# A change to a kernel

A Trainium2 kernel in Tile. Each change is traced through the code before it is run; then its result is given, and at the end why.

## The inputs

The reference program's inputs, by name, type and shape:

~~~text
x: float32 [4, 256, 256]
ctx_1024: float32 [4, 4096, 256]
L0_xattn_Wq: float32 [256, 256]
L0_xattn_bq: float32 [256]
L0_xattn_Wk: float32 [256, 256]
L0_xattn_bk: float32 [256]
L0_xattn_Wv: float32 [256, 256]
L0_xattn_bv: float32 [256]
L0_xattn_Wh: float32 [256, 256]
L0_xattn_bh: float32 [256]
L0_attn_Wqkv: float32 [256, 768]
L0_attn_bqkv: float32 [768]
L0_attn_Wout: float32 [256, 256]
L0_attn_bout: float32 [256]
L0_attn_omega: float32 [2, 16, 16, 32]
L0_attn_quad_nodes: float32 [2]
L0_attn_quad_weights: float32 [2]
L0_ffn_w_gate: int32 [768, 256]
L0_ffn_w_up: int32 [768, 256]
L0_ffn_w_down: int32 [256, 768]
~~~

## The kernel

This version passes the check below.

~~~python
import itertools
import math
from contextlib import ExitStack
import numpy as np
import concourse.bass as bass
import concourse.tile as tile
from concourse import mybir
from concourse._compat import with_exitstack
from concourse.masks import make_identity
F32 = mybir.dt.float32
I32 = mybir.dt.int32
AF = mybir.ActivationFunctionType
ALU = mybir.AluOpType
AX = mybir.AxisListType
PSUM = bass.MemoryType.PSUM
ET = mybir.EngineType
P = 128
B, T, D = 4, 256, 256
S = 4096
H, HD = 16, 16
KC = D // P
NT = B * T // P
NQ = H // 4
CH = 512
NCH = S // CH
KT = CH // P
VW = H * (HD + 1) + 16
VP = 8 * (HD + 1) + 16
R, M = 2, 32
HID = 768
NH = HID // P
LN_EPS = 1e-5
@with_exitstack
def perceiver_layer(
    ctx: ExitStack, tc: tile.TileContext,
    x, ctxT, wqP, bqP, wkP, bkP, wvP, bvP, whT, bh,
    wqkv, bqkv, wout, bout, omega, nodes, weights, w_gate, w_up, w_down,
    out,
):
    nc = tc.nc
    const = ctx.enter_context(tc.tile_pool(name="const", bufs=1))
    def load(src, shape, name, dtype=F32, queue=None, pool=const):
        t = pool.tile(shape, dtype, tag=name, name=name)
        (queue or nc.scalar).dma_start(out=t, in_=src)
        return t
    xr = const.tile([P, NT, D], F32, tag="xr", name="xr")
    def load_x(b):
        nc.sync.dma_start(
            out=xr[:, 2 * b : 2 * b + 2, :],
            in_=x[b * T : (b + 1) * T, :].rearrange("(t p) d -> p t d", p=P),
        )
    load_x(0)
    eps = const.tile([P, 1], F32, tag="eps", name="eps")
    nc.gpsimd.memset(eps, LN_EPS)
    ident = const.tile([P, P], F32, tag="ident", name="ident")
    make_identity(nc, ident)
    wq_sb = const.tile([P, KC, NQ * P], F32, tag="wq_sb", name="wq_sb")
    bq_sb = const.tile([P, NQ], F32, tag="bq_sb", name="bq_sb")
    bk_sb, bqu_sb = (const.tile([P, KC], F32, tag=name, name=name) for name in ("bk_sb", "bqu_sb"))
    def load_queries():
        for to, src, queue in ((bk_sb, bkP, nc.scalar), (bqu_sb, bqP, nc.gpsimd)):
            for q in range(NQ):
                queue.dma_start(
                    out=to[64 * (q % 2) : 64 * (q % 2) + 64, q // 2 : q // 2 + 1],
                    in_=src.rearrange("(j r) q -> j r q", r=32)[:, 1 : 1 + HD, q : q + 1],
                )
        nc.scalar.dma_start(out=wq_sb, in_=wqP)
        nc.scalar.dma_start(out=bq_sb, in_=bqP)
    bvT = const.tile([P, H], F32, tag="bvT", name="bvT")
    def load_rest():
        q = nc.sync
        for r in range(P // HD):
            q.dma_start(
                out=bvT[r * HD : (r + 1) * HD, :],
                in_=bvP[: H * (HD + 1)].rearrange("(h e) -> e h", e=HD + 1)[:HD],
            )
        return (
            bvT,
            load(whT, [P, KC, D], "wh_sb", queue=q),
            load(bh.partition_broadcast(P), [P, D], "bh_sb", queue=q),
            load(wqkv, [P, KC, 3 * D], "wqkv_sb", queue=q),
            load(bqkv.partition_broadcast(P), [P, 3 * D], "bqkv_sb", queue=q),
            load(omega, [P, 2, P], "om_sb", queue=q),
            load(nodes, [P, 1], "nod", queue=q),
            load(weights, [P, 1], "wei", queue=q),
            load(wout, [P, KC, D], "wout_sb", queue=q),
            load(bout.partition_broadcast(P), [P, D], "bout_sb", queue=q),
            load(nodes[:, 0].partition_broadcast(P), [P, P], "nod_row", queue=q),
        )
    def layernorm(z, tiles, vector):
        n = len(tiles)
        mv = lnp.tile([P, n, 2], F32, tag="ln_mv", name="ln_mv")
        rs, ms = (lnp.tile([P, n], F32, tag=name, name=name) for name in ("ln_rs", "ln_ms"))
        def stats():
            for i, t in enumerate(tiles):
                st = lnp.tile([P, 6], F32, tag="ln_st", name="ln_st")
                nc.vector.bn_stats(st, xr[:, t, :])
                nc.vector.bn_aggr(mv[:, i, :], st)
        def root():
            nc.scalar.activation(rs, mv[:, :, 1], AF.Sqrt, bias=eps)
        def scaled():
            nc.vector.reciprocal(rs, rs)
            if not vector:
                nc.vector.scalar_tensor_tensor(ms, mv[:, :, 0], -1.0, rs, ALU.mult, ALU.mult)
            for i, t in enumerate(tiles):
                if vector:
                    nc.vector.tensor_scalar(
                        z(t), xr[:, t, :], mv[:, i, 0:1], rs[:, i : i + 1], ALU.subtract, ALU.mult
                    )
                else:
                    nc.scalar.activation(
                        z(t), xr[:, t, :], AF.Identity, bias=ms[:, i : i + 1], scale=rs[:, i : i + 1]
                    )
        return stats, root, scaled
    def inverse_root(v):
        y = lnp.tile(list(v.shape), F32, tag=f"ir_y{v.shape[1]}", name="ir_y")
        t = lnp.tile(list(v.shape), F32, tag=f"ir_t{v.shape[1]}", name="ir_t")
        def first():
            nc.vector.tensor_scalar(y.bitcast(I32), v.bitcast(I32), 1, None, ALU.arith_shift_right)
            nc.vector.tensor_scalar(y.bitcast(I32), y.bitcast(I32), -1, 0x5F3759DF, ALU.mult, ALU.add)
        def better():
            nc.vector.tensor_tensor(t, y, y, ALU.mult)
            nc.vector.scalar_tensor_tensor(t, t, -0.5, v, ALU.mult, ALU.mult)
            nc.vector.scalar_tensor_tensor(y, t, 1.5, y, ALU.add, ALU.mult)
        return y, [first, better, better, better]
    def normalised(z, tiles):
        n = len(tiles)
        mv = lnp.tile([P, n, 2], F32, tag="ln_mv", name="ln_mv")
        for i, t in enumerate(tiles):
            st = lnp.tile([P, 6], F32, tag="ln_st", name="ln_st")
            nc.vector.bn_stats(st, xr[:, t, :])
            nc.vector.bn_aggr(mv[:, i, :], st)
        v = lnp.tile([P, n], F32, tag="ln_v", name="ln_v")
        nc.vector.tensor_scalar(v, mv[:, :, 1], LN_EPS, None, ALU.add)
        rs, pieces = inverse_root(v)
        for piece in pieces:
            piece()
        for i, t in enumerate(tiles):
            nc.vector.tensor_scalar(
                z(t), xr[:, t, :], mv[:, i, 0:1], rs[:, i : i + 1], ALU.subtract, ALU.mult
            )
    def product4(out, lhsT, rhs, **flags):
        for j in range(4):
            js = slice(32 * j, 32 * j + 32)
            nc.tensor.matmul(out[js], lhsT=lhsT[:, js], rhs=rhs, **flags)
    keep = ctx.enter_context(tc.tile_pool(name="keep", bufs=1))
    qT = qkT = keep.tile([P, NQ, B * T], F32, tag="qT", name="qT")
    kts = [keep.tile([P, S], F32, tag=f"kt{i}", name="kt") for i in range(3)]
    qk = [kts[1][:, t * 2 * D : (t + 1) * 2 * D] for t in range(NT)]
    wff = keep.tile([P, 3 * KC * HID], F32, tag="wff", name="wff")
    nrm = keep.tile([P, NT, 2 * H], F32, tag="nrm", name="nrm")
    va = keep.tile([P, NT, VW], F32, tag="va", name="va")
    top, low, shift, fac = (
        keep.tile([P, 1], F32, tag=name, name=name) for name in ("top", "low", "shift", "fac")
    )
    lnp = ctx.enter_context(tc.tile_pool(name="lnp", bufs=2))
    dram = ctx.enter_context(tc.tile_pool(name="dram", bufs=2, space=bass.MemoryType.DRAM))
    psum = ctx.enter_context(tc.tile_pool(name="psum", bufs=8, space=PSUM))
    def bank(shape, name):
        return psum.tile(shape, F32, tag="b", name=name)
    rest = []
    def causal_in(b, norm_late=None):
        tiles = (2 * b, 2 * b + 1)
        z = lnp.tile([P, 2, D], F32, tag="z1", name="z1", bufs=4)
        got = []
        def norm():
            (norm_late or normalised)(lambda t: z[:, t % 2, :], tiles)
            for t in tiles:
                nc.gpsimd.tensor_tensor(xr[:, t, :], xr[:, t, :], rest[9], ALU.add)
        def turn():
            zT = lnp.tile([P, KC, T], F32, tag="zT1", name="zT1")
            got.append(zT)
            ps = bank([P, KC, 2, P], "tr1")
            for i in range(2):
                for k in range(KC):
                    nc.tensor.transpose(ps[:, k, i, :], z[:, i, k * P : (k + 1) * P], ident)
            (nc.scalar.copy if norm_late else nc.vector.tensor_copy)(zT.rearrange("p k (i t) -> p k i t", t=P), ps)
        sqs = {}
        def queries_keys(i):
            t, zT = tiles[i], got[0]
            ps = bank([P, 2 * D], "pqk")
            for k in range(KC):
                product4(
                    ps, zT[:, k, i * P : (i + 1) * P], rest[3][:, k, : 2 * D],
                    start=k == 0, stop=k == KC - 1,
                )
            nc.vector.tensor_tensor(qk[t], ps, rest[4][:, : 2 * D], ALU.add)
            sqs[i] = lnp.tile([P, 2 * D], F32, tag="sq", name="sq")
            nc.gpsimd.tensor_tensor(sqs[i], qk[t], qk[t], ALU.mult)
        def squares(i):
            nc.vector.tensor_reduce(
                nrm[:, tiles[i], :], sqs[i].rearrange("p (h d) -> p h d", d=HD), AX.X, ALU.add
            )
        def values():
            zT = got[0]
            ps = bank([P, 2, D], "pv1")
            for i in range(2):
                for k in range(KC):
                    product4(
                        ps[:, i, :], zT[:, k, i * P : (i + 1) * P], rest[3][:, k, 2 * D :],
                        start=k == 0, stop=k == KC - 1,
                    )
            for i in range(2):
                nc.vector.tensor_tensor(
                    va[:, tiles[i], : H * (HD + 1)].rearrange("p (h e) -> p h e", e=HD + 1)[:, :, :HD],
                    ps[:, i, :].rearrange("p (h d) -> p h d", d=HD),
                    rest[4][:, 2 * D :].rearrange("p (h d) -> p h d", d=HD), ALU.add,
                )
        return norm, turn, queries_keys, squares, values, z
    def normed_pieces(tiles):
        some = nrm[:, tiles[0] : tiles[-1] + 1, :].rearrange("p t h -> p (t h)")
        made = []
        def clipped():
            nc.vector.tensor_scalar(some, some, 1e-24, None, ALU.max)
            y, (first, *others) = inverse_root(some)
            made.extend([*others, lambda: nc.vector.tensor_copy(some, y)])
            first()
        return [clipped] + 4 * [lambda: made.pop(0)()]
    def qk_normed(t):
        to = qk[t].rearrange("p (h d) -> p h d", d=HD)
        nc.vector.tensor_tensor(to, to, nrm[:, t, :].unsqueeze(2).to_broadcast([P, 2 * H, HD]), ALU.mult)
    def qk_turned(t):
        ps = bank([P, 4, P], "tr_qk")
        for k in range(4):
            nc.tensor.transpose(ps[:, k, :], qk[t][:, k * P : (k + 1) * P], ident)
        (nc.scalar.copy if t >= NT - 2 else nc.vector.tensor_copy)(qkT[:, :, t * P : (t + 1) * P], ps)
    def feature(n, part):
        i = 2 * (n % 4) + part
        return kts[2 if n % 8 < 4 else 0][:, i * 2 * T : (i + 1) * 2 * T]
    def features(n):
        b, q = divmod(n, NQ)
        cs = slice(b * T, (b + 1) * T)
        pfs = [bank([P, 2, T], "pf") for _ in range(4)]
        for s in range(2):
            for i, pf in enumerate(pfs):
                rows = slice(32 * i, 32 * i + 32)
                nc.tensor.matmul(
                    pf[:, s, :], lhsT=rest[5][rows, q // 2, :], rhs=qkT[rows, 2 * s + q // 2, cs],
                    start=True, stop=True,
                )
        for i, pf in enumerate(pfs):
            f = feature(n + i // 2, i % 2)
            nc.vector.tensor_scalar(f, pf.rearrange("p s t -> p (s t)"), low, top, ALU.max, ALU.min)
            nc.scalar.activation(f, f, AF.Exp, bias=shift)
            nc.gpsimd.tensor_scalar(f[:, T:], f[:, T:], fac, 1.0, ALU.mult, ALU.mult)
    got, place = [], {}
    def attend(n, scalar=True):
        b, q = divmod(n, NQ)
        ats = []
        def scores():
            for part in range(2):
                f = feature(n, part)
                qf, kf = f[:, :T], f[:, T:]
                pas = [bank([P, 3, P], "pa") for _ in range(2)]
                for j, pa in enumerate(pas):
                    rows = slice(64 * j, 64 * j + 64)
                    nc.tensor.matmul(
                        pa[:, 0:2, :], lhsT=kf[rows, :P], rhs=qf[rows, :], start=True, stop=True
                    )
                for j, pa in enumerate(pas):
                    rows = slice(64 * j, 64 * j + 64)
                    nc.tensor.matmul(
                        pa[:, 2, :], lhsT=kf[rows, P:], rhs=qf[rows, P:], start=True, stop=True
                    )
                for pa in pas:
                    at = place["at"]()
                    if part == 0 and scalar:
                        nc.scalar.copy(at, pa)
                        nc.gpsimd.affine_select(
                            out=at[:, 0:3:2, :], in_=at[:, 0:3:2, :], compare_op=ALU.is_ge, fill=0.0, base=0,
                            pattern=[[0, 2], [1, P]], channel_multiplier=-1,
                        )
                    else:
                        nc.vector.tensor_tensor(at, pa, place["mask"], ALU.mult)
                    ats.append(at)
        def values():
            po = bank([P, T], "po")
            for i in range(2):
                for j, at in enumerate(ats):
                    c0 = (4 * q + j) * (HD + 1)
                    rhs = at[:, 2, :] if i else at[:, 0:2, :]
                    nc.tensor.matmul(
                        po[32 * j : 32 * j + 32, i * P : T], lhsT=va[:, 2 * b + i, c0 : c0 + 32], rhs=rhs,
                        start=i == 0, stop=i == 1,
                    )
            if scalar:
                oT = place["avT"]()
                nc.scalar.copy(oT, po)
            else:
                oT = lnp.tile([P, T], F32, tag="avT4", name="avT4", bufs=1)
                nc.vector.tensor_copy(oT, po)
            got.append(oT)
        def divide():
            pt = bank([P, 2, 8, 32], "pt_o")
            for m, oT in enumerate(got):
                for i in range(2):
                    nc.tensor.transpose(
                        pt[:, i, 4 * m : 4 * m + 4].rearrange("p j r -> p (j r)"), oT[:, i * P : (i + 1) * P], ident
                    )
            got.clear()
            den = lnp.tile([P, 2, 8], F32, tag="den", name="den")
            nc.vector.tensor_scalar(den, pt[:, :, :, HD], 1e-6, None, ALU.max)
            nc.vector.reciprocal(den, den)
            nc.vector.tensor_tensor(
                place["att"](b)[:, :, 64 * q - 64 : 64 * q + 64].rearrange("p t (j d) -> p t j d", d=HD),
                pt[:, :, :, :HD], den.unsqueeze(3).to_broadcast([P, 2, 8, HD]), ALU.mult,
            )
        return scores, values, divide
    def output(b):
        tiles = (2 * b, 2 * b + 1)
        oTs = []
        def turn():
            for t in tiles:
                oT = place["oT"]()
                ps = bank([P, KC, P], "tr_o")
                for k in range(KC):
                    nc.tensor.transpose(ps[:, k, :], place["att"](b)[:, t % 2, k * P : (k + 1) * P], ident)
                nc.scalar.copy(oT, ps)
                oTs.append(oT)
        def project():
            for t, oT in zip(tiles, oTs):
                py = bank([P, D], "py")
                for k in range(KC):
                    nc.tensor.matmul(py, lhsT=oT[:, k, :], rhs=rest[8][:, k, :], start=k == 0, stop=k == KC - 1)
                nc.vector.tensor_tensor(xr[:, t, :], py, xr[:, t, :], ALU.add)
        return turn, project
    wg, wu, wd = ws = [
        wff[:, i * KC * HID : (i + 1) * KC * HID].rearrange("p (n m) -> p n m", m=m)
        for i, m in enumerate((HID, HID, D))
    ]
    def weight_half(n):
        i, half = divmod(n, 2)
        w = ws[i].shape[1] // 2
        return i, ws[i][:, half * w : half * w + w, :], slice(half * w, half * w + w)
    def weight_load(n):
        i, to, part = weight_half(n)
        nc.sync.dma_start(out=to.bitcast(I32), in_=(w_gate, w_up, w_down)[i][:, part, :])
    def weight(n):
        i, to, _ = weight_half(n)
        nc.gpsimd.tensor_scalar(to, to.bitcast(I32), (1.0, 0.5, 1.0)[i] / 127.0, 1.0, ALU.mult, ALU.mult)
    def masks(mask):
        nc.gpsimd.memset(mask, 1.0)
        for i in (0, 2):
            nc.gpsimd.affine_select(
                out=mask[:, i, :], in_=mask[:, i, :], compare_op=ALU.is_ge, fill=0.0, base=0,
                pattern=[[1, P]], channel_multiplier=-1,
            )
        place["mask"] = mask
    def start_causal():
        zs = [causal_in(b) for b in range(B - 1)]
        n = 2 * (B - 1)
        mv = lnp.tile([P, n, 2], F32, tag="ln_mv6", name="ln_mv6", bufs=1)
        vs = [lnp.tile([P, m], F32, tag=f"ln_v{m}", name="ln_v", bufs=1) for m in (4, 2)]
        (rs0, roots0), (rs1, roots1) = [inverse_root(v) for v in vs]
        s2 = lnp.tile([P, R], F32, tag="s2", name="s2", bufs=1)
        rs2, roots2 = inverse_root(s2)
        def constants():
            nc.gpsimd.memset(va, 1.0)
            nc.vector.tensor_scalar(top, rest[6], 20.0, None, ALU.add)
            nc.vector.tensor_scalar(low, rest[6], -20.0, None, ALU.add)
            nc.vector.tensor_scalar(shift, rest[6], -1.0, None, ALU.mult)
            nc.vector.tensor_scalar(fac, rest[7], 0.0, 1.0 / M, ALU.max, ALU.mult)
            nc.vector.tensor_scalar(s2, rest[10][:, : R * M : M], 0.0, 2.0, ALU.max, ALU.mult)
        def scaled():
            nc.vector.tensor_tensor(s2, s2, rs2, ALU.mult)
            om = rest[5].rearrange("p k (r m) -> p (k r) m", m=M)
            for i in range(4):
                to = om[:, R * i : R * i + R, :]
                nc.vector.tensor_tensor(to, to, s2.unsqueeze(2).to_broadcast([P, R, M]), ALU.mult)
        def stats(t):
            st = lnp.tile([P, 6], F32, tag="ln_st", name="ln_st")
            nc.vector.bn_stats(st, xr[:, t, :])
            nc.vector.bn_aggr(mv[:, t, :], st)
            nc.vector.tensor_scalar(vs[t // 4][:, t % 4 : t % 4 + 1], mv[:, t, 1:2], LN_EPS, None, ALU.add)
        def normal(t):
            r = (rs0, rs1)[t // 4][:, t % 4 : t % 4 + 1]
            nc.vector.tensor_scalar(
                zs[t // 2][5][:, t % 2, :], xr[:, t, :], mv[:, t, 0:1], r, ALU.subtract, ALU.mult
            )
            nc.gpsimd.tensor_tensor(xr[:, t, :], xr[:, t, :], rest[9], ALU.add)
        (_, turn0, qk0, sq0, v0, _), (_, turn1, qk1, sq1, v1, _), (_, turn2, qk2, sq2, v2, _) = zs
        def call(f, *args):
            return lambda: f(*args)
        steps, step4 = [attend(n) for n in range(NQ)], attend(NQ, False)
        turn_o, project_o = output(0)
        z0 = lnp.tile([P, 2, D], F32, tag="z1", name="z1", bufs=4)
        plan = {
            -60: [constants], -59: roots2[:1], -58: roots2[1:2], -57: roots2[2:3], -56: roots2[3:], -55: [scaled],
            -54: [call(stats, 0)], -53: [call(stats, 1)], -52: [call(stats, 2)], -51: [call(stats, 3)],
            -50: roots0[:1], -49: roots0[1:2], -48: roots0[2:3], -47: roots0[3:],
            -46: [call(normal, 0)], -45: [call(normal, 1)], -44: [call(normal, 2)], -43: [call(normal, 3)],
            -34: [call(stats, 4)], -33: [call(stats, 5)],
            -32: roots1[:1], -31: roots1[1:2], -30: roots1[2:3], -29: roots1[3:],
            -28: [call(normal, 4)], -27: [call(normal, 5)],
            -26: [turn0], -25: [call(qk0, 0)], -24: [call(qk0, 1)], -23: [v0, call(sq0, 0)],
            -22: [turn1, call(sq0, 1)], -21: [call(qk1, 0)], -20: [call(qk1, 1)],
            -19: [v1, call(sq1, 0)], -18: [turn2, call(sq1, 1)], -17: [call(qk2, 0)], -16: [call(qk2, 1)],
            -15: [v2, call(sq2, 0)], -14: [call(sq2, 1)],
            -13: [call(qk_normed, 0)], -12: [call(qk_normed, 1)],
            -11: [call(qk_turned, 0)], -10: [call(qk_turned, 1)],
            -7: [call(weight_load, n) for n in range(6)],
            -4: [call(weight, 0)],
            -3: [call(features, 0)],
            -2: [call(weight, 1)],
            -1: [steps[0][0], call(weight, 2)],
            0: [steps[0][1], steps[1][0]],
            1: [call(features, 2)],
            2: [steps[1][1], call(weight, 3), call(qk_normed, 2)],
            3: [steps[1][2], steps[2][0]],
            4: [steps[2][1], steps[3][0]],
            5: [call(weight, 4), call(qk_normed, 3)],
            6: [steps[3][1], call(qk_turned, 2), call(qk_turned, 3)],
            7: [steps[3][2], call(weight, 5)],
            8: [turn_o, call(qk_normed, 4)],
            9: [call(features, 4)],
            10: [project_o],
            11: [call(normalised, lambda t: z0[:, t, :], (0, 1)), call(qk_turned, 4)],
            12: [call(qk_normed, 5)],
            13: [step4[0]],
            14: [call(qk_turned, 5)],
            15: [step4[1]],
        }
        for b, at in enumerate((-18, -11, -3)):
            for i, piece in enumerate(normed_pieces((2 * b, 2 * b + 1))):
                plan.setdefault(at + i, []).append(piece)
        return plan, z0
    finish, z0 = cross_attention(
        tc, xr, load_x, load_queries, load_rest, ctxT, wq_sb, bq_sb, bqu_sb, wkP, bk_sb, wvP, eps, ident, layernorm, product4,
        qT, kts, lnp, dram, bank, rest, start_causal, wff, place, masks)
    late = ctx.enter_context(tc.tile_pool(name="late", bufs=1))
    work = ctx.enter_context(tc.tile_pool(name="work", bufs=2))
    masks(late.tile([P, 3, P], F32, tag="mask", name="mask"))
    att = late.tile([P, NT, D], F32, tag="att", name="att")
    spare = late.tile([P, 1], F32, tag="spare", name="spare")
    place["att"] = lambda b: att[:, 2 * b : 2 * b + 2, :]
    place["at"] = lambda: work.tile([P, 3, P], F32, tag="at", name="at", bufs=8)
    place["avT"] = lambda: work.tile([P, T], F32, tag="avT", name="avT", bufs=3)
    place["oT"] = lambda: work.tile([P, KC, P], F32, tag="oT", name="oT")
    def load_root():
        nc.scalar.activation(spare, eps, AF.Sqrt)
    def norm_late(z, tiles):
        for piece in layernorm(z, tiles, True):
            piece()
        nc.scalar.activation(spare, eps, AF.Tanh)
    def feed_forward(b):
        tiles = (2 * b, 2 * b + 1)
        z = work.tile([P, 2, D], F32, tag="z", name="z") if b > 0 else z0
        zT = work.tile([P, KC, T], F32, tag="zT", name="zT")
        hT = work.tile([P, NH, T], F32, tag="hT", name="hT")
        def norm():
            norm_late(lambda t: z[:, t % 2, :], tiles)
        def turn():
            ps = bank([P, KC, 2, P], "tr_z")
            for j in range(2):
                for k in range(KC):
                    nc.tensor.transpose(ps[:, k, j, :], z[:, j, k * P : (k + 1) * P], ident)
            nc.scalar.copy(zT.rearrange("p k (j t) -> p k j t", t=P), ps)
        def hidden(m):
            pg, pu = bank([P, 2, T], "pg"), bank([P, 2, T], "pu")
            for ps, w in ((pg, wg), (pu, wu)):
                for i in range(2):
                    ns = slice((2 * m + i) * P, (2 * m + i + 1) * P)
                    for k in range(KC):
                        nc.tensor.matmul(
                            ps[:, i, :], lhsT=w[:, k, ns], rhs=zT[:, k, :], start=k == 0, stop=k == KC - 1
                        )
            th = work.tile([P, 2, T], F32, tag="th", name="th")
            nc.scalar.activation(th, pg, AF.Tanh, scale=0.5)
            nc.vector.scalar_tensor_tensor(th, th, 1.0, pg, ALU.add, ALU.mult)
            nc.vector.tensor_tensor(hT[:, 2 * m : 2 * m + 2, :], pu, th, ALU.mult)
        pds = {}
        def down(i, parts=range(NH)):
            t = tiles[i]
            if i not in pds:
                pds[i] = bank([P, D], "pd")
            pd = pds[i]
            for n in parts:
                nc.tensor.matmul(
                    pd, lhsT=hT[:, n, i * P : (i + 1) * P], rhs=wd[:, n, :], start=n == 0, stop=n == NH - 1
                )
            if NH - 1 not in parts:
                return
            o = work.tile([P, D], F32, tag="o", name="o")
            nc.vector.tensor_tensor(o, pd, xr[:, t, :], ALU.add)
            nc.sync.dma_start(out=out[t * P : (t + 1) * P, :], in_=o)
        return norm, turn, hidden, down
    with tc.manual_schedule(engines={ET.PE, ET.Activation, ET.DVE, ET.SP}):
        *divide15, project15 = finish
        NB = B * NQ
        norm3, turn3, qk3, sq3, v3, _ = causal_in(3, norm_late)
        ff = {0: feed_forward(0)}
        outputs = [output(b) for b in range(B)]
        ends = normed_pieces((6, 7))
        def call(f, *args):
            return lambda: f(*args)
        def norm(b):
            def begin():
                ff[b] = feed_forward(b)
                ff[b][0]()
            return begin
        def turn(b):
            return lambda: ff[b][1]()
        def hidden(b, m):
            return lambda: ff[b][2](m)
        def down(b, *args):
            return lambda: ff[b][3](*args)
        first = {
            6: divide15,
            8: [turn3],
            10: ends[2:] + [call(qk_normed, 6), call(qk_normed, 7)],
            13: [norm(2)],
        }
        fills = {
            4: [turn(0), call(features, 6)],
            5: [hidden(0, 0)],
            6: [call(features, 8), hidden(0, 1), project15, load_root],
            7: [norm3, hidden(0, 2)],
            8: [call(features, 10), call(qk3, 0), down(0, 0), outputs[1][0], call(qk3, 1), outputs[1][1], load_root],
            9: [norm(1), v3, call(sq3, 0), call(sq3, 1), down(0, 1), *ends[:2], turn(1)],
            10: [hidden(1, 0), call(qk_turned, 6), call(qk_turned, 7)],
            11: [call(features, 12), hidden(1, 1)],
            12: [hidden(1, 2), *outputs[2], load_root],
            13: [call(features, 14), down(1, 0), down(1, 1), turn(2)],
            14: [hidden(2, 0)],
            15: [hidden(2, 1)],
            16: [
                hidden(2, 2), *outputs[3], load_root, norm(3), down(2, 0), down(2, 1, range(3)), turn(3),
                down(2, 1, range(3, NH)), *[hidden(3, m) for m in range(NH // 2)], down(3, 0), down(3, 1),
            ],
        }
        steps = [attend(n) for n in range(NB)]
        for n in range(NQ, NB + 1):
            if n > NQ + 1:
                steps[n - 1][1]()
            if NQ < n < NB:
                steps[n][0]()
            for piece in first.get(n, []):
                piece()
            if n > NQ and n % 2 == 0:
                steps[n - 1][2]()
            for piece in fills[n]:
                piece()
def cross_attention(tc, xr, load_x, load_queries, load_rest, ctxT, wq_sb, bq_sb, bqu_sb, wkP, bk_sb, wvP, eps,
                    ident, layernorm, product4, qT, kts, lnp, dram, bank, rest,
                    start_causal, wff, place, masks):
    nc = tc.nc
    NU = B * NQ
    NS = S // (2 * P)
    LEAD = 3
    EARLY = 8
    with ExitStack() as st:
        big = st.enter_context(tc.tile_pool(name="big", bufs=1))
        upool = st.enter_context(tc.tile_pool(name="upool", bufs=4))
        vs = big.tile([P, NCH, KT, VP], F32, tag="v", name="v")
        neg0 = big.tile([P, 2, 4, 32], F32, tag="neg0", name="neg0")
        wk_sb = big.tile([P, KC, D], F32, tag="wk_sb", name="wk_sb")
        wv_sb = big.tile([P, KC, D], F32, tag="wv_sb", name="wv_sb")
        wide = st.enter_context(tc.tile_pool(name="wide", bufs=1))
        wk = wide.tile([P, KC, H, 32], F32, tag="wk", name="wk")
        wv = wide.tile([P, KC, VW], F32, tag="wv", name="wv")
        ones = big.tile([P, 1], F32, tag="ones", name="ones")
        small = st.enter_context(tc.tile_pool(name="small", bufs=2))
        epool = st.enter_context(tc.tile_pool(name="epool", bufs=2))
        pairs = [(what, p) for p in range(2 * B) for what in "kv"]
        items = [(what, p, c) for what, p in pairs for c in range(NCH)]
        contexts = []
        loads = iter(enumerate(items))
        def load_context():
            for i, (_, p, c) in itertools.islice(loads, 1):
                c0 = i % 4 * KC * CH
                t = wff[:, c0 : c0 + KC * CH].rearrange("p (k c) -> p k c", c=CH)
                nc.sync.dma_start(out=t, in_=ctxT[p // 2, c])
                contexts.append(t)
        def context(p, c):
            load_context()
            return contexts.pop(0)
        def key(p, c, queues=(nc.sync,) * 8):
            m, x = p % 2, context(p, c)
            ku = upool.tile([P, CH], F32, tag="ku", name="ku")
            made = []
            def half(part):
                pk = bank([P, CH // 2], "pk")
                made.append(pk)
                cs = slice(part * (CH // 2), (part + 1) * (CH // 2))
                for k in range(KC):
                    product4(
                        pk, wk_sb[:, k, m * P : (m + 1) * P], x[:, k, cs], start=k == 0, stop=k == KC - 1
                    )
            def out(part):
                cs = slice(part * (CH // 2), (part + 1) * (CH // 2))
                nc.scalar.activation(ku[:, cs], made.pop(), AF.Identity, bias=bk_sb[:, m : m + 1])
                for h in range(8 if part == 1 else 0):
                    r0 = 32 * (h % 4) + 1
                    queues[h].dma_start(
                        out=kts[(2 * p + h // 4) % 3][r0 : r0 + HD, c * CH : (c + 1) * CH],
                        in_=ku[h * HD : (h + 1) * HD, :],
                    )
            return half, out
        def value(p, c):
            m, x = p % 2, context(p, c)
            made = []
            def half(part):
                pv = bank([P, 2, P], "pv")
                made.append(pv)
                for i in range(2):
                    t0 = (2 * part + i) * P
                    for k in range(KC):
                        product4(
                            pv[:, i, :], x[:, k, t0 : t0 + P], wv_sb[:, k, m * P : (m + 1) * P],
                            start=k == 0, stop=k == KC - 1,
                        )
            def out(part):
                to = vs[:, c, 2 * part : 2 * part + 2, : 8 * (HD + 1)]
                nc.scalar.copy(
                    to.rearrange("p t (h d) -> p t h d", d=HD + 1)[:, :, :, :HD],
                    made.pop().rearrange("p t (h d) -> p t h d", d=HD),
                )
            return half, out
        def whole(item):
            half, out = item
            for part in range(2):
                half(part)
                out(part)
        mxs, qas, avs, es, rows_of = {}, {}, {}, {}, {}
        def maxima(s, heads):
            u, w = divmod(s, NS)
            b, q = divmod(u, NQ)
            c, i = divmod(w, 2)
            if heads and u not in mxs:
                mxs[u] = small.tile([P, 2, 4, NCH], F32, tag="mx", name="mx")
            kt, mx = kts[u % 3], mxs.get(u)
            ts = slice(b * T + i, (b + 1) * T, 2)
            pms = [bank([P, CH], "pm") for _ in heads]
            def products():
                for j, pm in zip(heads, pms):
                    rows = slice(32 * j, 32 * j + 32)
                    nc.tensor.matmul(
                        pm, lhsT=qT[rows, q, ts], rhs=kt[rows, c * CH : (c + 1) * CH],
                        start=True, stop=True,
                    )
            def reduce():
                for j, pm in zip(heads, pms):
                    nc.vector.tensor_reduce(mx[:, i, j, c : c + 1], pm, AX.X, ALU.max)
            return products, reduce
        def shift(u):
            b, q = divmod(u, NQ)
            qa = qas[u] = small.tile([P, T], F32, tag="qa", name="qa")
            if u == 0:
                nc.vector.tensor_reduce(neg0[:, :, :, 0], mxs.pop(u), AX.X, ALU.max, negate=True)
            else:
                neg = small.tile([P, 4, 2], F32, tag="neg", name="neg")
                nc.vector.tensor_reduce(neg.rearrange("p j i -> p i j"), mxs.pop(u), AX.X, ALU.max, negate=True)
                nc.gpsimd.tensor_copy(qa, qT[:, q, b * T : (b + 1) * T])
                for j in range(4):
                    nc.gpsimd.dma_start(
                        out=qa[32 * j : 32 * j + 1, :].rearrange("o (p i) -> o p i", i=2), in_=neg[:, j, :]
                    )
            def turn():
                pn = bank([P, T], "pn")
                for i in range(2):
                    nc.tensor.transpose(
                        pn[:, i::2], neg0[:, i].rearrange("p j r -> p (j r)"), ident
                    )
                nc.vector.tensor_tensor(qa, pn, qT[:, q, b * T : (b + 1) * T], ALU.add)
            return turn
        def scores(n, heads):
            u, w = divmod(n, NS)
            kt, qa = kts[u % 3], qas[u]
            pts = [bank([P, 2, T], "pt") for _ in heads]
            def products(i):
                for j, pt in zip(heads, pts):
                    rows = slice(32 * j, 32 * j + 32)
                    ks = slice((2 * w + i) * P, (2 * w + i + 1) * P)
                    nc.tensor.matmul(pt[:, i, :], lhsT=kt[rows, ks], rhs=qa[rows, :], start=True, stop=True)
            def exps():
                for j, pt in zip(heads, pts):
                    e = epool.tile([P, 2, T], F32, tag=f"e{j}", name=f"e{j}")
                    nc.scalar.activation(e, pt, AF.Exp, scale=0.25)
                    es[n, j] = e
            return products, exps
        def product(n):
            u, w = divmod(n, NS)
            q = u % NQ
            pav = bank([P, T], "pav")
            for i in range(2):
                t = 2 * w + i
                v = vs[:, t // KT]
                for h in range(4):
                    c0 = (4 * (q % 2) + h) * (HD + 1)
                    nc.tensor.matmul(
                        pav[32 * h : 32 * h + 32, :], lhsT=v[:, t % KT, c0 : c0 + 32],
                        rhs=es[n, h][:, i, :], start=i == 0, stop=i == 1,
                    )
            for h in range(4):
                del es[n, h]
            if w == 0:
                avs[u] = lnp.tile([P, T], F32, tag="av", name="av")
                nc.vector.tensor_copy(avs[u], pav)
            else:
                nc.vector.tensor_tensor(avs[u], pav, avs[u], ALU.add)
        def finish(u):
            b, q = divmod(u, NQ)
            av = avs.pop(u)
            queue = nc.sync if u >= NU - 2 else nc.gpsimd
            scr = dram.tile([P, T], F32, tag="scr", name="scr")
            queue.dma_start(out=scr, in_=av)
            sums = dram.tile([T // 16, 4, 16], F32, tag="sums", name="sums")
            queue.dma_start(out=sums.rearrange("m j a -> j m a"), in_=av[HD::32, :])
            if q % 2 == 0:
                rows_of[b] = lnp.tile([P, KC, 2, 4, 16], F32, tag="oT1", name="oT1")
            oT = rows_of[b]
            dn = lnp.tile([P, KC, 4, 16], F32, tag="dn", name="dn")
            for k in range(KC):
                for j in range(4):
                    queue.dma_start(
                        out=oT[:, k, q % 2, j],
                        in_=scr[32 * j : 32 * j + HD, k * P : (k + 1) * P].rearrange("e (r a) -> r e a", a=16),
                    )
                queue.dma_start(
                    out=dn[:, k],
                    in_=sums[8 * k : 8 * k + 8].rearrange("r j a -> r (j a)").unsqueeze(1).to_broadcast([P // HD, HD, 64]),
                )
            def one_over(k):
                nc.vector.reciprocal(dn[:, k], dn[:, k])
            def divide():
                to = oT[:, :, q % 2]
                nc.vector.tensor_tensor(to, to, dn, ALU.mult)
                for k in range(KC):
                    bias = rest[0][:, 4 * q : 4 * q + 4].unsqueeze(2).to_broadcast([P, 4, 16])
                    nc.gpsimd.tensor_tensor(to[:, k], to[:, k], bias, ALU.add)
            def project():
                t = 2 * b + q // 2
                del rows_of[b]
                py = bank([P, D], "py1")
                for k in range(KC):
                    product4(
                        py, oT[:, k].rearrange("p q j a -> p (q j a)"), rest[1][:, k, :], start=k == 0, stop=k == KC - 1
                    )
                nc.vector.tensor_tensor(xr[:, t, :], py, xr[:, t, :], ALU.add)
            return [lambda: one_over(0), lambda: one_over(1), divide] + ([project] if q % 2 == 1 else [])
        def queries(b):
            z = lnp.tile([P, 2, D], F32, tag="z1", name="z1", bufs=4)
            got = []
            def norm():
                return layernorm(lambda t: z[:, t % 2, :], (2 * b, 2 * b + 1), b == 0)
            def turn():
                zT = lnp.tile([P, KC, T], F32, tag="zT1", name="zT1")
                got.append(zT)
                for i in range(2):
                    ps = bank([P, KC, P], "tr")
                    for k in range(KC):
                        nc.tensor.transpose(ps[:, k, :], z[:, i, k * P : (k + 1) * P], ident)
                    nc.scalar.copy(
                        zT.rearrange("p k (r a) -> p k a r", a=16)[:, :, 8 * i : 8 * i + 8],
                        ps.rearrange("p k (a r) -> p k a r", r=16),
                    )
            def project():
                for i in range(2):
                    ps = bank([P, T], "pq")
                    for k in range(KC):
                        product4(
                            ps, wq_sb[:, k, i * P : (i + 1) * P], got[0][:, k, :], start=k == 0, stop=k == KC - 1
                        )
                    nc.scalar.activation(
                        qT[:, i, b * T : (b + 1) * T], ps, AF.Identity, bias=bq_sb[:, i : i + 1]
                    )
            def spread(m):
                ps = bank([P, T], "pqu")
                for k in range(KC):
                    product4(
                        ps, wqu[:, k, m * P : (m + 1) * P], got[0][:, k, :], start=k == 0, stop=k == KC - 1
                    )
                qu = upool.tile([P, T], F32, tag="qu", name="qu")
                nc.scalar.activation(qu, ps, AF.Identity, bias=bqu_sb[:, m : m + 1])
                for h in range(8):
                    r0 = 32 * (h % 4) + 1
                    nc.gpsimd.dma_start(
                        out=qT[r0 : r0 + HD, 2 * m + h // 4, b * T : (b + 1) * T], in_=qu[h * HD : (h + 1) * HD, :]
                    )
            return norm, turn, project, spread
        nc.gpsimd.memset(qT[:, 2:, :T], 0.0)
        nc.gpsimd.memset(qT[:, :, T:], 0.0)
        with tc.manual_schedule(engines={ET.PE, ET.Activation, ET.DVE, ET.SP}):
            nc.sync.dma_start(out=wk, in_=wkP.rearrange("p k (h r) -> p k h r", r=32))
            for b in range(1, B):
                load_context()
                load_x(b)
            nc.sync.dma_start(out=wv, in_=wvP)
            tmp = small.tile([P, 1], F32, tag="first", name="first")
            nc.scalar.activation(tmp, eps, AF.Sqrt)
            load_queries()
            nc.vector.tensor_reduce(ones, ident.rearrange("p (j r) -> p r j", r=32)[:, 0, :], AX.X, ALU.add)
            def fill(kt, c0, c1, engine=nc.vector):
                engine.tensor_copy(kt[:, c0 * CH : c1 * CH], ones.to_broadcast([P, (c1 - c0) * CH]))
            warm = bank([P, P], "warm")
            for _ in range(11):
                nc.tensor.matmul(warm, lhsT=ident, rhs=ident, start=True, stop=True)
            def headed(src, to):
                for k in range(KC):
                    nc.scalar.copy(to[:, k].rearrange("p (h d) -> p h d", d=HD), src[:, k, :, 1 : 1 + HD])
            qs = [queries(b) for b in range(B)]
            for i in range(2):
                fill(kts[i], 0, 2)
            normal = [q[0]() for q in qs]
            for piece in normal[0]:
                piece()
            headed(wk, wk_sb)
            qs[0][1]()
            for i in range(2):
                fill(kts[i], 2, NCH)
            normal[1][0]()
            whole(key(0, 0, (nc.sync, nc.scalar) * 2 + (nc.sync,) * 4))
            qs[0][2]()
            for piece in normal[1][1:]:
                piece()
            flat = vs.rearrange("p c t v -> p (c t) v")
            nc.vector.memset(flat[:, :, : 8 * (HD + 1)].rearrange("p t (h e) -> p t h e", e=HD + 1)[:, :, :, HD], 1.0)
            nc.vector.memset(flat[:, :, 8 * (HD + 1) :], 1.0)
            nc.vector.memset(neg0, 0.0)
            whole(key(0, 1))
            wqu = wide.tile([P, KC, 2 * D], F32, tag="wk", name="wqu")
            headed(wq_sb.rearrange("p k (h r) -> p k h r", r=32), wqu[:, :, :D])
            for k in range(KC):
                nc.scalar.copy(
                    wv_sb[:, k, :].rearrange("p (h d) -> p h d", d=HD),
                    wv[:, k, : H * (HD + 1)].rearrange("p (h e) -> p h e", e=HD + 1)[:, :, :HD],
                )
            def filled(c):
                return lambda: nc.scalar.copy(
                    kts[2][:, 2 * c * CH : 2 * (c + 1) * CH], ones.to_broadcast([P, 2 * CH])
                )
            def keys(c):
                return lambda: whole(key(0, c))
            def values(c):
                return lambda: whole(value(0, c))
            def turned(b):
                return qs[b][1]
            def queried(b, m):
                return lambda: qs[b][3](m)
            behind = [
                [keys(2), turned(1)],
                [keys(3), filled(0)],
                [queried(1, 0), queried(1, 1)],
                [keys(4), filled(1)],
                [queried(0, 1), turned(2)],
                [keys(5)],
                [queried(2, 0), queried(2, 1)],
                [keys(6), filled(2)],
                [turned(3), queried(3, 0)],
                [keys(7)],
                [queried(3, 1)],
                [values(0), filled(3)],
                [],
                [values(1)],
                [],
                [values(2), values(3)],
            ]
            parts = dict(zip((0, 1, 2, 5, 6, 7), (*normal[2], *normal[3])))
            extra = {1: 0, 3: 1, 5: 2}
            for g in range(NS):
                products, reduce = maxima(g, range(4))
                products()
                if g in parts:
                    parts[g]()
                reduce()
                if g == NS - 1:
                    turn = shift(0)
                for piece in behind[g]:
                    piece()
                if g in extra:
                    products, reduce = maxima(NS + extra[g], range(4))
                    products()
                    reduce()
            turn()
            rest.extend(load_rest())
            for t in range(NT):
                nc.gpsimd.tensor_tensor(xr[:, t, :], xr[:, t, :], rest[2], ALU.add)
            later = {}
            plan = {}
            masks(wide.tile([P, KC, VW], F32, tag="wv", name="mask").rearrange("p k v -> p (k v)")[:, : 3 * P].rearrange(
                "p (i t) -> p i t", t=P))
            att0 = wide.tile([P, KC, 2 * D], F32, tag="wk", name="att0")
            place["att"] = lambda b: att0[:, :, :D]
            place["at"] = lambda: upool.tile([P, CH], F32, tag="ku", name="at")[:, : 3 * P].rearrange("p (i t) -> p i t", t=P)
            place["avT"] = lambda: upool.tile([P, T], F32, tag="qu", name="avT")
            place["oT"] = lambda: upool.tile([P, T], F32, tag="qu", name="oT").rearrange("p (k t) -> p k t", t=P)
            for n in range(NU * NS + 1):
                u, w = divmod(n, NS)
                if w == NS - LEAD and u + 1 < NU:
                    shift(u + 1)
                if n < NU * NS:
                    s = n + NS + LEAD
                    for heads in ((0, 1), (2, 3)) if s < NU * NS else ((0, 1, 2, 3),):
                        products, exps = scores(n, heads)
                        more = maxima(s, [h for h in range(4) if h not in heads])
                        products(0)
                        more[0]()
                        products(1)
                        exps()
                        more[1]()
                i, half = divmod(n + EARLY, 2)
                if i < len(items) - NCH:
                    if half == 0:
                        what, p, c = items[i + NCH]
                        item = (key if what == "k" else value)(p, c)
                    item[0](half)
                if n == NU * NS - NS - 60:
                    plan, z0 = start_causal()
                for piece in plan.pop(n - (NU * NS - NS), []):
                    piece()
                if n > 0:
                    product(n - 1)
                if i < len(items) - NCH:
                    item[1](half)
                if w == 0 and u > 0:
                    left = finish(u - 1)
                    if u < NU:
                        for at, piece in zip((8, 9, 10, 12), left):
                            later[n + at] = piece
                if n in later:
                    later.pop(n)()
        return left, z0
def _heads_apart(w, ones):
    out = np.zeros((H, 32) + w.shape[1:], w.dtype)
    out[:, 1 : 1 + HD] = w.reshape((H, HD) + w.shape[1:])
    if ones:
        out[:, 0] = 1
    return out.reshape((H * 32,) + w.shape[1:])
def _rows(w):
    return w.reshape(-1, P, w.shape[-1]).transpose(1, 0, 2)
def _laid_out(x, ctx_1024, p):
    f32 = np.float32
    wv = np.zeros((VW, D), f32)
    bv = np.zeros((VW,), f32)
    wv[: H * (HD + 1)].reshape(H, HD + 1, D)[:, :HD] = p["xattn_Wv"].reshape(H, HD, D)
    bv[: H * (HD + 1)].reshape(H, HD + 1)[:, :HD] = p["xattn_bv"].reshape(H, HD)
    bv[: H * (HD + 1)].reshape(H, HD + 1)[:, HD] = 1
    om = np.zeros((2, 4, 2, HD, 2, R, M), f32)
    by_head = p["attn_omega"].transpose(1, 2, 0, 3).reshape(2, 4, 2, HD, R, M)
    for j in range(2):
        om[:, :, j, :, j] = by_head[:, :, j]
    per_feature = lambda v: np.tile(np.repeat(v, M), 2).reshape(P, 1)
    return {
        "x": x.reshape(B * T, D),
        "ctxT": ctx_1024.reshape(B, NCH, CH, KC, P).transpose(0, 1, 4, 3, 2),
        "wqP": _rows(_heads_apart(p["xattn_Wq"], False).T),
        "bqP": _heads_apart(p["xattn_bq"], False).reshape(NQ, P).T,
        "wkP": _rows(_heads_apart(p["xattn_Wk"], False).T),
        "bkP": _heads_apart(p["xattn_bk"], True).reshape(NQ, P).T,
        "wvP": _rows(wv.T),
        "bvP": bv,
        "whT": _rows(p["xattn_Wh"].T),
        "bh": p["xattn_bh"],
        "wqkv": _rows(p["attn_Wqkv"]),
        "bqkv": p["attn_bqkv"],
        "wout": _rows(p["attn_Wout"]),
        "bout": p["attn_bout"],
        "omega": om.reshape(2, P, P).transpose(1, 0, 2),
        "nodes": per_feature(p["attn_quad_nodes"]),
        "weights": per_feature(p["attn_quad_weights"]),
        "w_gate": _rows(p["ffn_w_gate"].T),
        "w_up": _rows(p["ffn_w_up"].T),
        "w_down": _rows(p["ffn_w_down"].T),
    }
def kernel(**inputs):
    import concourse.bacc as _bacc
    from concourse.bass_utils import run_bass_kernel_spmd as _run
    params = {k[3:]: np.asarray(v) for k, v in inputs.items() if k.startswith("L0_")}
    laid_out = _laid_out(np.asarray(inputs["x"]), np.asarray(inputs["ctx_1024"]), params)
    nc = _bacc.Bacc("TRN2", target_bir_lowering=False, num_devices=1)
    arrays, args = {}, []
    for name, a in laid_out.items():
        a = np.ascontiguousarray(a)
        arrays[f"in_{name}_dram"] = a
        args.append(
            nc.dram_tensor(f"in_{name}_dram", a.shape, mybir.dt.from_np(a.dtype), kind="ExternalInput").ap()
        )
    out = nc.dram_tensor("out_0_dram", (B * T, D), F32, kind="ExternalOutput").ap()
    with tile.TileContext(nc) as tc:
        perceiver_layer(tc, *args, out)
    r = _run(nc, [arrays], core_ids=[0])
    return r.results[0]["out_0_dram"].reshape(B, T, D)
~~~

## The check

Each version is built for the chip and then run in the instruction-level simulator with its race detector on. The run must end, and the outputs must be finite and agree with the reference within bounds. A version can fail by a data race, a semaphore race, a deadlock, NaN or inf, wrong values, a read of memory that it has not written, or a refusal by the build. The simulator fills memory that was never written with NaN and refuses most reads of bytes that still belong to an earlier tile. Tile gives a tile its slot at its first write; tiles of one tag take their slots in the order in which the code first writes them, while other ready work may be reordered; a deadlock over slots is found when the kernel is built.

## Change 1, to the kernel above

~~~diff
--- before.py
+++ after.py
@@ -398,20 +398,18 @@
             -15: [v2, call(sq2, 0)], -14: [call(sq2, 1)],
             -13: [call(qk_normed, 0)], -12: [call(qk_normed, 1)],
             -11: [call(qk_turned, 0)], -10: [call(qk_turned, 1)],
-            -7: [call(weight_load, n) for n in range(6)],
-            -4: [call(weight, 0)],
+            -4: [call(weight_load, n) for n in range(6)],
             -3: [call(features, 0)],
-            -2: [call(weight, 1)],
-            -1: [steps[0][0], call(weight, 2)],
+            -1: [steps[0][0]],
             0: [steps[0][1], steps[1][0]],
             1: [call(features, 2)],
-            2: [steps[1][1], call(weight, 3), call(qk_normed, 2)],
+            2: [steps[1][1], call(qk_normed, 2)],
             3: [steps[1][2], steps[2][0]],
             4: [steps[2][1], steps[3][0]],
-            5: [call(weight, 4), call(qk_normed, 3)],
-            6: [steps[3][1], call(qk_turned, 2), call(qk_turned, 3)],
-            7: [steps[3][2], call(weight, 5)],
-            8: [turn_o, call(qk_normed, 4)],
+            5: [call(qk_normed, 3), call(weight, 0)],
+            6: [steps[3][1], call(qk_turned, 2), call(qk_turned, 3), call(weight, 1)],
+            7: [steps[3][2], call(weight, 2), call(weight, 3)],
+            8: [turn_o, call(qk_normed, 4), call(weight, 4), call(weight, 5)],
             9: [call(features, 4)],
             10: [project_o],
             11: [call(normalised, lambda t: z0[:, t, :], (0, 1)), call(qk_turned, 4)],
@@ -884,6 +882,8 @@
             place["at"] = lambda: upool.tile([P, CH], F32, tag="ku", name="at")[:, : 3 * P].rearrange("p (i t) -> p i t", t=P)
             place["avT"] = lambda: upool.tile([P, T], F32, tag="qu", name="avT")
             place["oT"] = lambda: upool.tile([P, T], F32, tag="qu", name="oT").rearrange("p (k t) -> p k t", t=P)
+            count = len(items) - NCH
+            halves = {2 * i + half - EARLY + (4 if i >= count - 4 else 0): (i, half) for i in range(count) for half in range(2)}
             for n in range(NU * NS + 1):
                 u, w = divmod(n, NS)
                 if w == NS - LEAD and u + 1 < NU:
@@ -898,8 +898,9 @@
                         products(1)
                         exps()
                         more[1]()
-                i, half = divmod(n + EARLY, 2)
-                if i < len(items) - NCH:
+                made = halves.get(n)
+                if made is not None:
+                    i, half = made
                     if half == 0:
                         what, p, c = items[i + NCH]
                         item = (key if what == "k" else value)(p, c)
@@ -910,7 +911,7 @@
                     piece()
                 if n > 0:
                     product(n - 1)
-                if i < len(items) - NCH:
+                if made is not None:
                     item[1](half)
                 if w == 0 and u > 0:
                     left = finish(u - 1)
~~~

### Trace

1. The diff, in order.
- Plan, first lines: the six `weight_load` calls move from key -7 to key -4. The calls `weight(0)` to `weight(2)` leave keys -4, -2 and -1. These touch `wff` on the SP queue and on GpSimd.
- Plan, later lines: `weight(0..5)` move to keys 5, 6, 7, 7, 8, 8, in place in `wff`.
- New `count` and `halves`: a dictionary from `n` to `(i, half)`, with the last four items 4 trips later.
- Loop head: `made = halves.get(n)` replaces `divmod(n + EARLY, 2)`. It touches PSUM tag `b`, `wff` context slots and `vs`.
- Loop tail: `item[1](half)` is guarded by `made is not None`.

2. Does the dictionary reproduce the old schedule? NU = 16, NS = 16 and NU*NS = 256. There are 16 pairs of 8 chunks, so `items` has 128 entries and `count` = 120.
- At n = 0 the old code gave i = 4, half 0. The new key 2*4+0-8 = 0 gives the same, which is `items[12]` = value(0, 4). The prologue made keys 0..7 and values 0..3, so nothing is missed.
- Middle: i = 60 has keys 112 and 113, as before.
- i = 115 has 222 and 223. i = 116 has 224+4 = 228 and 229; i = 119 has 234 and 235.
- Keys 224..227 are absent, and no key is given twice. Keys for i = 0..3 are negative and never looked up, as those items belong to the prologue.
Each half 0 is directly followed by its half 1, so `item` is the right pair.

3. Are names safe? `made` at this level is a new local of `cross_attention`; `key` and `value` each bind their own `made` list, which their nested functions close over. `i` and `half` are read only under `made is not None`. `item` is set at n = 0, before any use. The comprehension has its own scope, and `half` inside `key` is that function's local.

4. Do the delayed values arrive before their readers? Items 124..127 are value(7, 4..7), needed by u = 14 and 15. `product(n)` reads `vs[:, t // KT]` with t = 2w+i, so chunk c is first needed at w = 2c.
- c = 4: halves out at n = 228 and 229; the first reader is `product(232)`, written at trip 233.
- c = 5: out at 230 and 231; reader `product(234)` at trip 235.
- c = 6: out at 232 and 233; reader at trip 237.
- c = 7: out at 234 and 235; reader `product(238)` at trip 239.
All writes precede their reads in program order. Chunks 0..3 are out at 216..223, unchanged, before `product(224)` at trip 225.

5. Do they overwrite data still wanted by u = 13? `product(223)` is written at trip 224 and reads c = 7. The delayed writes come at 228 and later, so the old pair is finished. For c = 0..3 the writes at 216..223 follow u = 13's reads of w = 0..7, written at trips 209..216; c = 0 at 216 follows `product(209)`, written at 210. Tile turns these orders into waits from the accesses.

6. Does `weight_load` now destroy a context still being read? Contexts use columns 0..4095 of `wff` in four slots of 1024; `wff` has 4608 columns. `context` loads one and pops one, with three preloaded, so the item 124 call at n = 228 issues load 127 into slot 3. That slot was last read by item 123, at n = 223. The final read is `item[0](1)` at n = 235, matmuls on slot 3. Key -4 is n = 236, one trip later. With the old key, n = 233, loads would have preceded reads at 234 and 235; the move to 236 closes this. Tile orders the load behind those PE reads.

7. Can the SP queue, kept in program order, jam? The `weight_load` DMAs wait on PE work of trips up to 235. The next SP work is `finish(14)` at n = 240, since u >= NU-2 uses `nc.sync`. The trip-235 PE work needs only earlier loads, and none of it needs a later SP instruction. No cycle.

8. Are the weights converted before use, and after their load? `weight(n)` reads `to.bitcast(I32)` and writes `to` at n = 245..248, in code after the loads at 236. All six are called: 0 at key 5, 1 at 6, 2 and 3 at 7, 4 and 5 at 8. The first reader is `hidden(0, 0)` in `fills[5]`, after the loop. The operation, shape and SBUF operands on GpSimd are unchanged.

9. Do plan keys survive the removals? `normed_pieces` land at -18..-14, -11..-7 and -3..1 through `setdefault(at + i, [])`. Keys -7 and -2 no longer exist literally, so `setdefault` creates them with the DVE piece only. Keys -4, 5, 6, 7 and 8 occur once each. The plan is made at n = 180 (key -60) and ends at key 15, n = 255, inside the loop.

10. Can the PSUM slots deadlock? `pv` is held from `item[0]` until `item[1]`, across plan pieces and `product`. At n = 229 the order on PE is the score and maximum tiles, `pv`, `tr_qk`, `pav`. Their releases are ACT exps, DVE reductions, a DVE copy of `tr_qk`, a DVE add of `pav`, and the ACT copy of `pv`. At most three tiles are open when `pav` is first written, in addition to the score and maximum tiles whose evacuations come earlier in ACT and DVE order. The old schedule also had halves at 229 and 230 beside `qk_turned`. The new trips 232..235 meet keys -8..-5, which hold only DVE pieces and no bank. With 8 slots no release sits behind its own waiter.

11. Does GpSimd order create a cycle? It is outside the manual set. `weight` depends only on loads and allocates no tile; `fac` scaling and `affine_select` do not depend on `wff`. Delayed weights only occupy GpSimd for later ready work.

12. Weighing. No certain fault is found. The riskiest new access is `weight_load` at n = 236 over context slot 3, last read by matmuls at n = 235; the key change to -4 orders it after. The second is value(7, 7) at 235 against `product(238)`, with four trips of margin. The forecast is a pass.

Verdict before the run: it passes the check (chance of passing: 92 in 100).

### Result

The version passed the check. It also gave the right result on a Trainium2 chip.

## Why change 1 passed

A near version produced NaN or inf:

~~~text
NonfiniteError: wff_79 has 2014 nan elements, 49.169921875%
~~~

From that version to this one:

~~~diff
--- before.py
+++ after.py
@@ -399,5 +399,5 @@
             -13: [call(qk_normed, 0)], -12: [call(qk_normed, 1)],
             -11: [call(qk_turned, 0)], -10: [call(qk_turned, 1)],
-            -7: [call(weight_load, n) for n in range(6)],
+            -4: [call(weight_load, n) for n in range(6)],
             -3: [call(features, 0)],
             -1: [steps[0][0]],
~~~

The riskiest place is `wff`, which holds both the context slots and the later feed-forward weights. `halves` delays the last item, 127, to n = 234 and 235. It reads slot 127 % 4 = 3, columns 3072 to 4095, which the `w_down` halves of `weight_load` overwrite (3072 to 3839 and 3840 to 4607). In the passing version `-4: [call(weight_load, n) for n in range(6)]` puts those loads at n = 236, after the last read in program order.

At the near version's `-7` they come at n = 233. Within that trip `item[0](1)` of item 126 precedes the plan pieces, but item 127 comes a trip later. Tile orders conflicting accesses as the code writes them, so item 127 reads the integer weights as F32. A small negative int32 is a NaN pattern, about half of signed weights. The message fits: 2014 is 49.169921875% of 4096 elements, or 128 partitions by 32 columns, one `lhsT[:, js]` slice of `product4` in `value`. That this slice is item 127's is likely; the message names only `wff_79`. The rule comes from the code: the load must follow the slot's last read in program order.

The trace in hindsight. Step 6 decided it: it placed the last slot 3 read at 235, the loads at 236, and foresaw that key -7 would put loads before the reads of 234 and 235. The near run's NaN confirms that.

Step 10 is loose in saying that keys -8..-5 "hold only DVE pieces". `normed_pieces` for b = 1 fill -11 to -7, so -8 and -7 hold a DVE piece, and -6 and -5 hold nothing. Its conclusion that no bank is taken there stands.

The pass settles for the check the doubts on bank slots and SP order in steps 7 and 10, and the value order in steps 4 and 5. The chip run gave the right result as well.

To carry over. When work that reads a shared buffer is delayed, recompute the trip of its last read and check that every load reusing those columns is written after it, including the order of calls inside one trip.
